# A change to a kernel

A Trainium2 kernel in raw Bass. Each change is traced through the code before it is run; then its result is given, and at the end why.

## The inputs

From the reference program:

~~~python
kernel_name = 'mk_decoder_preln_d2_seqx_r8_99a5a8'
~~~

The reference program's inputs, by name, type and shape:

~~~text
x: float32 [4, 256, 256]
ctx_2048: float32 [4, 256, 256]
itok_BxS_13_99985: int32 [4, 256]
L0_attn_Wqkv: float32 [256, 768]
L0_attn_Wo: float32 [256, 256]
L0_ffn_Wg: float32 [16, 256]
L0_ffn_W1: float32 [16, 176, 256]
L0_ffn_W3: float32 [16, 176, 256]
L0_ffn_W2: float32 [16, 256, 176]
L0_ffn_Ws1: float32 [352, 256]
L0_ffn_Ws3: float32 [352, 256]
L0_ffn_Ws2: float32 [256, 352]
L1_attn_w_qkv: float32 [768, 256]
L1_attn_w_proj: float32 [256, 256]
L1_ffn_w_gate: float32 [1024, 256]
L1_ffn_w_up: float32 [1024, 256]
L1_ffn_w_down: float32 [256, 1024]
L1_ffn_ln_weight: float32 [1024]
~~~

## The kernel

This version passes the check below. Parts that the changes do not touch are left out, as marked.

~~~python
from contextlib import ExitStack
import numpy as np
import concourse.bass as bass
from concourse import mybir
ALU = mybir.AluOpType
ACT = mybir.ActivationFunctionType
AX = mybir.AxisListType
F32 = mybir.dt.float32
F16 = mybir.dt.float16
BF16 = mybir.dt.bfloat16
I32 = mybir.dt.int32
U32 = mybir.dt.uint32
RADD = bass.bass_isa.ReduceOp.add
RMAX = bass.bass_isa.ReduceOp.max
P = 128
B, S, D = 4, 256, 256
T = B * S
KT = D // P
JT = S // P
# ... lines 20 to 22 left out
INTER, E0 = 176, 16
SHARED = 2 * INTER
MOE_ROWS = E0 * INTER + SHARED
MOE_TILES = -(-MOE_ROWS // P)
MOE_PAD = MOE_TILES * P
MOE_PAIRS = -(-MOE_TILES // 2)
E1, F1 = 4, 256
# ... lines 30 to 41 left out
ALL_MOE = B * MOE_PAIRS
MIXED = {it: (MOE_PAIRS * (it - 2), MOE_PAIRS) for it in range(2, 2 + B)}
MIXED[6] = (ALL_MOE, 2 * HASH_PAIRS)
MIXED[7] = (ALL_MOE + 2 * HASH_PAIRS, HASH_PAIRS)
MIXED[8] = (ALL_MOE + 3 * HASH_PAIRS, HASH_PAIRS)
def pair_of(n):
    return ("moe", n // MOE_PAIRS, n % MOE_PAIRS) if n < ALL_MOE else \
           ("hash", (n - ALL_MOE) // HASH_PAIRS, (n - ALL_MOE) % HASH_PAIRS)
# ... lines 50 to 57 left out
def tiles_of(n):
    return 1 if n < ALL_MOE and 2 * (n % MOE_PAIRS) + 1 == MOE_TILES else 2
# ... lines 60 to 67 left out
W_SLICES = 3 * B
# ... lines 69 to 91 left out
def gate_bank(n):
    return 4 + n % 2 if n < ALL_MOE else (4, 5, 1)[(n - ALL_MOE) % 3]
def up_bank(n):
    return 5 - n % 2 if n < ALL_MOE else gate_bank(n)
C_ID, C_QK, C_KQ, C_COS, C_SIN, C_SELH, C_PAD = 0, P, 2 * P, 3 * P, 3 * P + 32, 3 * P + 64, 3 * P + 80
C_COLS = C_PAD + 12
def constants():
    c = np.zeros((P, C_COLS), np.float32)
    r = np.arange(P)
    c[:, C_ID:C_ID + P] = np.eye(P)
    c[:, C_QK:C_QK + P] = np.where(r[None, :] > r[:, None], MASKED, 0.0)
    c[:, C_KQ:C_KQ + P] = np.where(r[:, None] > r[None, :], MASKED, 0.0)
    inv = (1.0 / np.float32(10000.0) ** (2.0 * np.arange(HD // 2, dtype=np.float32) / HD)).astype(np.float32)
    th = np.outer(np.arange(S, dtype=np.float32), inv).astype(np.float32)
    cos, sin = np.cos(th).astype(np.float32), np.sin(th).astype(np.float32)
    c[:, C_COS:C_COS + 32] = np.repeat(cos, 2, axis=1).reshape(JT, P, HD).transpose(1, 0, 2).reshape(P, 32)
    s2 = np.stack([-sin, sin], axis=-1).reshape(S, HD)
    c[:, C_SIN:C_SIN + 32] = s2.reshape(JT, P, HD).transpose(1, 0, 2).reshape(P, 32)
    for row in (0, 16, 64, 80):
# ... lines 111 to 129 stand in the diff
        def sb(name, shape, dt, at=None):
            size = int(np.prod(shape[1:])) * {F32: 4, F16: 2, BF16: 2, I32: 4}[dt]
            if at is None:
                at = cursor[0]
                cursor[0] += -(-size // 32) * 32
            t = nc.alloc_sbuf_tensor_at(name, shape, dt, offset=at)
            assert at + size <= nc.sbuf_usable_end, (name, at + size)
            return t
        def sig(name, per=1):
            return Signal(ctx.enter_context(nc.semaphore(name)), per)
        xs = sb("xs", [P, 2 * B, D], F32)
        cst = sb("cst", [P, C_COLS], F32)
        id16 = sb("id16", [P, P], F16)
# ... lines 143 to 150 left out
        c8 = sb("c8", [P, B, KT, D], F16)
        wt = sb("wt", [P, 3, TERN], F16, at=wt_at)
        assert cursor[0] >= wt_at + 3 * TERN * 2
        wt0 = sb("wt0", [P, TERN], F16)
        csw = sb("csw", [P, B, KT, 2], F32)
        ch = sb("ch", [P, B, KT, D], F16)
        cl = sb("cl", [P, B, KT, D], F16)
        wh = [sb(f"w{n}h", [P, W_COLS], F16) for n in (1, 3)]
        wl = [sb(f"w{n}l", [P, W_COLS], F16) for n in (1, 3)]
        w2h = sb("w2h", [P, W_COLS], F16)
        w2l = sb("w2l", [P, W_COLS], F16)
        stage_at = cursor[0]
        stage = sb("stage", [P, STAGES, W_SLICE], F32)
        w0s = sb("w0s", [P, 2080], F32, at=stage_at)
        hs = sb("hs", [P, 3, 512], F32, at=stage_at)
        hh = sb("hh", [P, 2, 512], F16, at=stage_at + 6144)
# ... lines 167 to 173 stand in the diff
        pk0 = sb("pk0", [P, 2, 2, 512], F32)
        pk1e = sb("pk1e", [P, 2, 512], F32)
        qst = sb("qst", [P, JT, H, 64], F16)
        kst = sb("kst", [P, JT, H, 64], F16)
# ... lines 178 to 186 left out
        yTh = sb("yTh", [P, KT, S], F16)
        yTl = sb("yTl", [P, KT, S], F16)
        ra_at = cursor[0]
# ... lines 190 to 209 left out
        qh = sb("qh", [P, JT, D], F16)
        qq = sb("qq", [P, JT, D], F16)
        lgt = sb("lgt", [P, JT, E0], F32)
        lnm = sb("lnm", [P, JT], F32)
        lex = sb("lex", [P, JT, E0], F32)
        lsm = sb("lsm", [P, JT], F32)
        lrc = sb("lrc", [P, JT], F32)
        prob = sb("prob", [P, JT, E0], F32)
# ... lines 218 to 220 left out
        gs = sb("gs", [P, JT, 4], F32)
        gs1 = sb("gs1", [P, JT, 4], F32)
        mk = sb("mk", [P, JT, 20], F32)
# ... lines 224 to 235 stand in the diff
        wms = sb("wms", [P, 5], F32)
        winv = sb("winv", [P, 5], F32)
        cam = sb("cam", [P, 16], F32)
# ... lines 239 to 242 left out
        w_at = stage_at - 6 * 2 * W_COLS
# ... lines 244 to 264 left out
        cd = sb("cd", [P, E1, KT, D], F32, at=w_at + 55616)
        ps = ctx.enter_context(nc.psum_tensor("ps", [P, 8, 512], F32))
        def bank16(n, dt=F16):
            return ps[:, n, :].bitcast(dt)
        ident = cst[:, C_ID:C_ID + P]
        def slice_of(q):
# ... lines 271 to 273 left out
            return (w1, w3, w2)[n][:, cols], high[:, cols], low[:, cols]
# ... lines 275 to 277 left out
        d_id = sig("d_id")
        d_wqkv = sig("d_wqkv")
        d_w0 = sig("d_w0")
# ... lines 281 to 286 stand in the diff
        d_out = sig("d_out", 16)
        k_pool = sig("k_pool")
        k_const = sig("k_const")
# ... lines 290 to 342 left out
        ctk_ok = sig("ctk_ok")
        lg_ex = sig("lg_ex")
        cw_T = sig("cw_T")
        cw_ok = sig("cw_ok")
        wst_hi = sig("wst_hi")
        wst_lo = sig("wst_lo")
        abs_ok = sig("abs_ok")
        p_step = sig("p_step")
        t_scale = sig("t_scale")
# ... lines 352 to 358 stand in the diff
        e_hi = sig("e_hi")
        e_lo = sig("e_lo")
        e_add = sig("e_add")
# ... lines 362 to 371 left out
        f_ev = sig("f_ev", 2)
        f_dn = sig("f_dn")
        f_add = sig("f_add")
# ... lines 375 to 380 stand in the diff
        xb = xs[:, :, :].rearrange("p (b j) d -> p b j d", b=B)
        order = [("head", 0), ("head", 1)]
        for it in range(ITS):
# ... lines 384 to 393 left out
        for it in range(ITS):
# ... lines 395 to 398 left out
        for it in range(ITS):
# ... lines 400 to 402 left out
        for it in range(ITS - 1):
# ... lines 404 to 407 left out
        def _(sp):
            sp.dma_start(xb[:, 0:1], x_v[:, 0:1]).then_inc(d_x.sem, 16)
            sp.dma_start(cst[:, :], const).then_inc(d_c.sem, 16)
            sp.dma_start(w0s[:, 0:KT * QKV], w0[:, 0:KT * QKV]).then_inc(d_wqkv.sem, 16)
            sp.dma_start(id16[:, :], ident16).then_inc(d_id.sem, 16)
            sp.dma_start(xb[:, 1:B], x_v[:, 1:B]).then_inc(d_rest.sem, 16)
            sp.dma_start(w0s[:, KT * QKV:2048], w0[:, KT * QKV:2048]).then_inc(d_w0.sem, 16)
# ... lines 415 to 431 stand in the diff
            with sp.Fori(0, B) as b:
                sp.wait_ge(f_add.sem, 2 * b + 2)
                sp.dma_start(out_v[:, bass.ds(b, 1)], xb[:, bass.ds(b, 1)]).then_inc(d_out.sem, 16)
            sp.wait_ge(d_out.sem, 16 * B)
        @block.gpsimd
        def _(g):
            def rsqrt_ln(kind, b):
# ... lines 439 to 448 left out
                if by_scalar(kind, b):
                    g.wait_ge(rstd_ok.sem, ln + 1)
                    g.tensor_tensor(nmr[:, ln % 2, :], nsh[:, ln % 2, :], rstd[:, ln % 2, :], ALU.mult).then_inc(shift_ok.sem, 1)
            def split_lo(q):
# ... lines 453 to 456 left out
                for a in range(0, W_SLICE, LOW_PIECE):
                    cols = slice(a, a + LOW_PIECE)
                    last = g.tensor_tensor(low[:, cols], stage[:, q % STAGES, cols], high[:, cols], ALU.subtract)
                last.then_inc(wst_lo.sem, 1)
            def limited(it, n):
                for par in range(2):
                    g.wait_ge(p_ok.sem, p_ok.at(it, 2 * n + par + 1))
                    part = pk1[n // 3][:, par, :].rearrange("p (h q) -> p h q", q=P) if n % 3 == 0 else \
# ... lines 465 to 470 stand in the diff
                ins.then_inc(p_step.sem, 1)
                g.wait_ge(p_step.sem, step[0])
            def ternary(n):
                g.wait_ge(abs_ok.sem, 2 * n + 3)
                stepped(g.partition_all_reduce(aall[:, 0:4], asum[:, 0:4], P, RADD))
                stepped(g.tensor_tensor(wsc[:, 0:1], aall[:, 0:1], aall[:, 1:2], ALU.add))
                if n == 0:
                    g.tensor_scalar(wms[:, 0:1], wsc[:, 0:1], 1.0 / (QKV * D), 1e-5, ALU.mult, ALU.max)
                    stepped(g.tensor_scalar(wms[:, 1:2], aall[:, 2:3], 1.0 / (D * D), 1e-5, ALU.mult, ALU.max))
                else:
                    stepped(g.tensor_scalar(wms[:, n + 1:n + 2], wsc[:, 0:1], 1.0 / (INNER * D), 1e-5, ALU.mult, ALU.max))
                ks = slice(0, 2) if n == 0 else slice(n + 1, n + 2)
                g.tensor_tensor(winv[:, ks], wms[:, ks], half[:, 2:2 + ks.stop - ks.start], ALU.pow).then_inc(t_scale.sem, 1)
                g.wait_ge(t_scale.sem, n + 1)
                parts = [(0, QKV * KT, 0), (QKV * KT, TERN, 1)] if n == 0 else [(0, TERN, n + 1)]
                w = tstage[:, :]
                for a, z, k in parts:
                    last = g.tensor_scalar(w[:, a:z], w[:, a:z], winv[:, k:k + 1], ROUND, ALU.mult, ALU.add)
                stepped(last)
                stepped(g.tensor_scalar(w, w, ROUND + 1.0, ROUND - 1.0, ALU.min, ALU.max))
                if n == 1:
                    g.wait_ge(lg_ok.sem, B)
                    g.wait_ge(xa_ok.sem, B)
                g.tensor_scalar(wt0[:, :] if n == 0 else wt[:, n - 1, :], w, -ROUND, 1.0, ALU.add, ALU.mult).then_inc(tern_q.sem, 1)
            def products(t, c):
# ... lines 496 to 501 left out
                g.tensor_tensor(fw[:, j, c * 512:(c + 1) * 512], fh[:, j, c * 512:(c + 1) * 512],
                                lnwb[:, c * 512:(c + 1) * 512], ALU.mult).then_inc(f_w.sem, 1)
# ... lines 504 to 512 left out
            def low_parts(it, j):
# ... lines 514 to 516 left out
                g.tensor_tensor(qst[:, j, :, 2 * HD:3 * HD], q, qst[:, j, :, 0:HD], ALU.subtract)
                g.tensor_tensor(kst[:, j, :, HD:2 * HD], k, kst[:, j, :, 0:HD], ALU.subtract).then_inc(qk_st.sem, 1)
            def cleared():
# ... lines 520 to 523 left out
                for vt in vts:
                    g.memset(vt[:, :, :, :], 0.0)
                g.memset(qst[:, :, :, 48:64], 0.0)
# ... lines 527 to 533 stand in the diff
            def context_maximum():
                g.wait_ge(c_amax.sem, 1)
                g.partition_all_reduce(cam2[:, :], cam[:, :], P, RMAX).then_inc(c_all.sem, 1)
            def context_split():
                g.wait_ge(c_hi.sem, 1)
                for b in range(B):
                    last = g.tensor_tensor(cl[:, b, :, :], cs[:, b, :, :], ch[:, b, :, :], ALU.subtract)
# ... lines 541 to 552 left out
            for q in range(7, W_SLICES):
                split_lo(q)
            low_parts(2, 0)
            low_parts(2, 1)
            rsqrt_ln("context", 1)
# ... lines 558 to 606 stand in the diff
            limited(6, 2)
            limited(6, 3)
            limited(6, 4)
            limited(6, 5)
            ternary(3)
# ... lines 612 to 644 left out
        def _(pe):
            def turn32(src, ready, value, bank=7):
                pe.wait_ge(ready, value)
                for kt in range(KT):
                    for j in range(JT):
                        mm = pe.transpose(ps[:, bank, kt * S + j * P:kt * S + (j + 1) * P],
                                          src[:, j, kt * P:(kt + 1) * P], ident)
                mm.then_inc(fT.sem, 1)
            def awake(bank, count):
                for _ in range(count):
                    pe.matmul(ps[:, bank, :], idb[:, :], selh[:, 0:4, :], start=True, stop=True, skip_group_check=True)
# ... lines 656 to 662 stand in the diff
                    for j in range(JT):
                        mm = pe.transpose(bank16(bank)[:, kt * S + j * P:kt * S + (j + 1) * P],
                                          src[:, j, kt * P:(kt + 1) * P], id16[:, :])
# ... lines 666 to 672 left out
            def unit(n):
                first = 8 * (n // 3)
                return ([first + 2 * i for i in range(4)], P) if n % 3 == 0 else \
                       ([first + 4 * (n % 3 - 1) + 2 * i for i in range(2)], S)
# ... lines 677 to 693 left out
            def scores_max(it, n):
# ... lines 695 to 697 left out
                if it == 0 and n == 0:
                    pe.wait_ge(k_const.sem, 1)
                    pe.wait_ge(k_pool.sem, 3)
# ... lines 701 to 716 left out
                first = max_bank(it, n)
                for par in range(2):
                    bank = ps[:, first + par, :].rearrange("p (h k) -> p h k", k=width)
# ... lines 720 to 734 left out
            def maxima_turned(it):
                pe.wait_ge(m_lo.sem, m_lo.at(it, 1))
                if 2 <= it <= B + 1:
                    pe.wait_ge(cw_ok.sem, it - 1)
# ... lines 739 to 742 left out
            def scores_exp(it, n):
# ... lines 744 to 753 left out
                first = exp_bank(it, n)
                for par in range(2):
                    if is_limited(it):
                        break
                    bank = ps[:, first + par, :].rearrange("p (h q) -> p h q", q=width)
# ... lines 759 to 822 left out
            def project(it, j):
                if it == ITS:
                    return
                if j == 0:
# ... lines 827 to 829 left out
                    if it == B:
                        pe.wait_ge(tern_q.sem, 1)
# ... lines 832 to 836 left out
                for bank, a, z in ((6, 0, 512), (7, 512, QKV)):
                    if it < B:
                        mm = three(ps[:, bank, 0:z - a], lh, ll, lambda kt: W(w0h, kt, a, z), lambda kt: W(w0l, kt, a, z))
                    else:
                        for kt in range(KT):
                            mm = pe.matmul(ps[:, bank, 0:z - a], lh(kt), wt0[:, kt * QKV + a:kt * QKV + z],
                                           start=(kt == 0), stop=(kt == 1))
                mm.then_inc(qkv_ok.sem, 1)
            def router_turned(it):
                pe.wait_ge(ctk_ok.sem, it)
# ... lines 847 to 853 stand in the diff
            def logits(b):
                pe.wait_ge(f_lo.sem, f_turn["router", b] + 1)
                s = slot_of("moe", b)
                for j in range(JT):
                    rows = slice(j * P, (j + 1) * P)
                    mm = three(ps[:, back_bank(b + 1), j * E0:(j + 1) * E0],
                               lambda kt: yah[:, s, kt, rows], lambda kt: yal[:, s, kt, rows],
                               lambda kt: WG(w0h, kt), lambda kt: WG(w0l, kt))
                mm.then_inc(lg_ok.sem, 1)
            def gate(n):
                kind, b, p = pair_of(n)
# ... lines 865 to 876 stand in the diff
                    pe.wait_ge(e_add.sem, turn - 2)
                    if turn == 2 * HASH_PAIRS + 2:
# ... lines 879 to 881 left out
                first_product(n, 0, gate_bank(n), e_a)
            def up(n):
# ... lines 884 to 890 stand in the diff
                s = slot_of(kind, b)
                for par in range(tiles_of(n)):
                    for m, (a, c) in enumerate(((0, 0), (0, 1), (1, 0))):
                        for kt in range(KT):
                            w = (wh, wl)[a][which][:, kt * MOE_PAD + (2 * p + par) * P:kt * MOE_PAD + (2 * p + par + 1) * P] \
                                if kind == "moe" else (ch, cl)[a][:, p, kt, par * P:(par + 1) * P]
# ... lines 897 to 912 stand in the diff
                if kind == "moe":
                    pe.wait_ge(e_lo.sem, n + 1)
                    if p == 0 and b:
                        pe.wait_ge(xm_ok.sem, b)
                    bank, first, final = 1, p == 0, n + 1 == pairs_upto(kind, b)
                    terms = [(hh[:, n % 2], w2h), (hh[:, n % 2], w2l), (hl[:, n % 2], w2h)]
                else:
                    pe.wait_ge(e_hb.sem, n + 1)
                    if n == ALL_MOE:
                        pe.wait_ge(d_cd.sem, 16)
                    bank, first, final = gate_bank(n), True, True
                    terms = [(hs[:, n % 3], None)]
                for par in range(last + 1):
                    for j in range(JT):
                        for m, (inner, w) in enumerate(terms):
                            w = cd[:, p, par, :] if w is None else w[:, (2 * p + par) * D:(2 * p + par + 1) * D]
                            mm = pe.matmul(ps[:, bank, j * D:(j + 1) * D],
                                           inner[:, par * S + j * P:par * S + (j + 1) * P], w,
                                           start=(first and par == 0 and j == 0 and m == 0),
                                           stop=(final and par == last and m + 1 == len(terms)),
                                           skip_group_check=True)
                mm.then_inc(e_dn.sem, 1)
            def gates(it, k):
                if k < MIXED.get(it, (0, 0))[1]:
                    gate(MIXED[it][0] + k)
            def ups(it, k):
                if k < MIXED.get(it, (0, 0))[1]:
# ... lines 940 to 947 stand in the diff
                if is_mixture(it):
                    down(MIXED[it][0] + MOE_PAIRS - 1)
            def gate_up(t, c):
# ... lines 951 to 954 left out
                if u == 0:
                    pe.wait_ge(tern_q.sem, 4)
# ... lines 957 to 970 left out
            def rounded_turned(b):
                bank = rounded_bank(b)
# ... lines 973 to 1265 left out
        def _(act):
            first_cols = KT * QKV
            def first_weights_high(part):
                cols = (slice(0, first_cols), slice(first_cols, 2080))[part]
                act.wait_ge((d_wqkv, d_w0)[part].sem, (16, 32)[part])
                act.activation(w0h[:, cols], w0s[:, cols], ACT.Copy).then_inc(w0_hi.sem, 1)
            def masks_made():
# ... lines 1273 to 1276 left out
                act.activation(selh[:, :, :], cst[:, C_SELH:C_SELH + H, None].to_broadcast([P, H, P]),
                               ACT.Copy).then_inc(k_const.sem, 1)
            def context_high():
                act.wait_ge(d_ctx.sem, 16)
                act.activation(ch[:, :, :, :], cs[:, :, :, :], ACT.Copy).then_inc(c_hi.sem, 1)
# ... lines 1282 to 1295 left out
            def split_hi(kind, b, dst, bank=7):
                act.wait_ge(fT.sem, f_turn[kind, b] + 1)
                act.activation(dst, ps[:, bank, :].rearrange("p (k t) -> p k t", k=KT), ACT.Copy).then_inc(f_hi.sem, 1)
            def output_high(it):
                split_hi("output", it, yTh[:, :, :])
            def rounded_rows(kind, b):
# ... lines 1302 to 1311 left out
                act.activation(dst[:, :, :], qf[:, :, :], ACT.Copy, bias=-ROUND).then_inc(ready.sem, 1)
            def quantised(kind, b, bank=7):
                act.wait_ge(q_T.sem, q_turn[kind, b] + 1)
                act.activation(yTh[:, :, :], bank16(bank)[:, 0:KT * S].rearrange("p (k t) -> p k t", k=KT),
                               ACT.Copy).then_inc(q_ev.sem, 1)
# ... lines 1317 to 1323 left out
            def stacks(it, j):
                if it == ITS:
                    return
                if it == 0 and j == 0:
                    act.wait_ge(k_pool.sem, 3)
# ... lines 1329 to 1337 left out
            def turned_queries(it, u):
# ... lines 1339 to 1341 left out
                act.activation(qTs[it % 2][:, 4 * u:4 * u + 4, :], bank16(6)[:, :].rearrange("p (a t) -> p a t", a=4),
                               ACT.Copy).then_inc(st_a.sem, 1)
            def turned_keys(it, u):
# ... lines 1345 to 1347 left out
                act.activation(kTs[it % 2][:, 4 * u:4 * u + 4, :], bank16(7)[:, :].rearrange("p (a t) -> p a t", a=4),
                               ACT.Copy).then_inc(st_d.sem, 1)
            def turned(it, h):
                act.wait_ge(av_ok.sem, av_ok.at(it, 2 * h + 2))
                act.activation(oTs[:, :, :], ps[:, 0, :].rearrange("p (g t) -> p g t", g=2), ACT.Copy).then_inc(oT_ok.sem, 1)
# ... lines 1353 to 1357 left out
            def maxima_turned(it):
                act.wait_ge(m_T.sem, m_T.at(it, 1))
                act.activation(mT[:, :], bank16(0, BF16)[:, 0:S], ACT.Copy).then_inc(m_ok.sem, 1)
            def exponentials(it, n):
# ... lines 1362 to 1364 left out
                for par in range(2):
                    dst = pk1[n // 3][:, par, :] if n % 3 == 0 else pk0[:, n % 3 - 1, par, :]
                    act.activation(dst, ps[:, exp_bank(it, n) + par, :], ACT.Exp,
# ... lines 1368 to 1372 left out
                    quantised("head", it)
            def router_exp(b):
                act.wait_ge(lg_d.sem, b + 1)
# ... lines 1376 to 1382 stand in the diff
                    act.wait_ge(c_done.sem, 1)
                    act.wait_ge(c_lo.sem, 1)
                act.activation(slice_of(q)[1], stage[:, q % STAGES, :], ACT.Copy).then_inc(wst_hi.sem, 1)
# ... lines 1386 to 1393 left out
            def silu_of(n):
                act.wait_ge(e_a.sem, n + 1)
                if n >= 3:
                    act.wait_ge(e_lo.sem if n - 3 < ALL_MOE else e_dn.sem, n - 2)
# ... lines 1398 to 1404 stand in the diff
                act.activation(hh[:, n % 2, 0:w], hs[:, n % 3, 0:w], ACT.Copy).then_inc(e_hi.sem, 1)
            def sil(it, k):
                first, count = MIXED.get(it, (0, 0))
                if k and is_mixture(it):
                    inner_high(first + k - 1)
                if k < count:
                    silu_of(first + k)
            def high_left(it):
                if is_mixture(it):
                    inner_high(MIXED[it][0] + MOE_PAIRS - 1)
            def rounded_turned(b):
                act.wait_ge(fr_T.sem, b + 1)
                act.activation(fyT[:, b % 2, :, :], bank16(rounded_bank(b))[:, 0:KT * S].rearrange("p (k t) -> p k t", k=KT),
                               ACT.Copy).then_inc(fr_ev.sem, 1)
# ... lines 1419 to 1437 left out
            def down(t):
                for c in range(2):
                    act.wait_ge(f_qT.sem, f_qT.at(t, c + 1))
                    act.activation(fqT[:, t % 2, 4 * c:4 * c + 4, :],
                                   ps[:, FFN_TURN + c, :].rearrange("p (c t) -> p c t", c=4),
                                   ACT.Copy, bias=-ROUND).then_inc(f_ev.sem, 1)
# ... lines 1444 to 1625 left out
        def _(dve):
            start, count = [0], [0]
            def link(ins):
                count[0] += 1
                ins.then_inc(v_step.sem, 1)
                dve.wait_ge(v_step.sem, start[0] + count[0])
            TT, TS = dve.tensor_tensor, dve.tensor_scalar
# ... lines 1633 to 1655 left out
            def normalised(kind, b, dst=y, own=True):
# ... lines 1657 to 1664 left out
                for j in range(JT):
                    last = TS(dst[:, j, :], tile_of(b % B, j), mv[:, ln % 2, j, 0:1], rstd[:, ln % 2, j:j + 1],
                              ALU.subtract, ALU.mult)
# ... lines 1668 to 1671 left out
                return xs[:, 2 * b + j, :]
            def constants_made():
                dve.wait_ge(d_c.sem, 16)
# ... lines 1675 to 1681 stand in the diff
                for e in range(1, E1):
                    last = TS(tge[:, :, e], tkf[:, :], float(e * (VOCAB // E1)), None, ALU.is_ge)
                link(last)
                TT(toh[:, :, :], tge[:, :, 0:E1], tge[:, :, 1:E1 + 1], ALU.subtract).then_inc(t_ok.sem, 1)
            def first_weights_low(part):
                a, z = ((0, KT * QKV), (KT * QKV, 2080))[part]
                dve.wait_ge(w0_hi.sem, part + 1)
                TT(w0l[:, a:z], w0s[:, a:z], w0h[:, a:z], ALU.subtract).then_inc(w0_lo.sem, 1)
# ... lines 1690 to 1709 left out
            def split_lo(kind, b, dst, high, bank=7):
                dve.wait_ge(f_hi.sem, f_turn[kind, b] + 1)
                TT(dst, ps[:, bank, :].rearrange("p (k t) -> p k t", k=KT), high, ALU.subtract).then_inc(f_lo.sem, 1)
# ... lines 1713 to 1715 left out
            def int8(kind, b, src, scales):
# ... lines 1717 to 1725 left out
                TS(sc[:, 0:2], ri[:, 0:2], 127.0, None, ALU.mult).then_inc(r_sc.sem, 1)
            def low_parts(it, j):
# ... lines 1728 to 1733 left out
                TT(kst[:, j, :, HD:2 * HD], k, kst[:, j, :, 0:HD], ALU.subtract).then_inc(qk_st.sem, 1)
            def maximum(it, n):
# ... lines 1736 to 1738 left out
                first = 8 * (n // 3) + (4 * (n % 3 - 1) if n % 3 else 0)
# ... lines 1740 to 1774 left out
            def queries_keys(it, j):
# ... lines 1776 to 1778 left out
                if it < B:
# ... lines 1780 to 1788 left out
                    TT(rr[:, j, :], rA[:, :], rB[:, :], ALU.add).then_inc(rope_ok.sem, 1)
                else:
                    TS(rr[:, j, :], ps[:, 6, :], scalh[:, it % 2, j:j + 1], None, ALU.mult).then_inc(rope_ok.sem, 1)
                dve.wait_ge(rope_ok.sem, rope_ok.at(it, j + 1))
            def router_scores(b):
# ... lines 1794 to 1796 left out
                TT(lgt[:, :, :], lg, lnm[:, :, None].to_broadcast([P, JT, E0]), ALU.add).then_inc(lg_d.sem, 1)
            def router_groups(b):
# ... lines 1799 to 1810 left out
                link(TT(gs[:, :, :], gm[:, :, 0:4], gr[:, :, 0:4], ALU.is_gt))
                link(TS(gs1[:, :, :], gs[:, :, :], -1.0, None, ALU.add))
            def router_experts(b):
                for j in range(JT):
                    last = TT(cw[:, j, :].rearrange("p (g e) -> p g e", g=4), prob[:, j, :].rearrange("p (g e) -> p g e", g=4),
                              gs[:, j, :, None].to_broadcast([P, 4, 4]), ALU.mult)
                link(last)
                for j in range(JT):
                    last = TT(mk[:, j, 0:E0].rearrange("p (g e) -> p g e", g=4), cw[:, j, :].rearrange("p (g e) -> p g e", g=4),
                              gs1[:, j, :, None].to_broadcast([P, 4, 4]), ALU.add)
                link(last)
                for j in range(JT):
                    last = dve.max(tt[:, j, :], mk[:, j, 0:E0])
                link(last)
                link(dve.tensor_copy(tt[:, :, 4:8], mk[:, :, 16:20]))
# ... lines 1826 to 1845 stand in the diff
                TT(hl[:, n % 2, 0:w], hs[:, n % 3, 0:w], hh[:, n % 2, 0:w], ALU.subtract).then_inc(e_lo.sem, 1)
            def own_added(n):
                kind, b, p = pair_of(n)
                turn = n - ALL_MOE
# ... lines 1850 to 1854 left out
                for j in range(JT):
                    last = dve.scalar_tensor_tensor(tile_of(b, j), ps[:, gate_bank(n), j * D:(j + 1) * D],
                                                    toh[:, 2 * b + j, p:p + 1], tile_of(b, j), ALU.mult, ALU.add)
                last.then_inc(e_add.sem, 1)
                dve.wait_ge(e_add.sem, turn + 1)
            def hb(it, k):
                first, count = MIXED.get(it, (0, 0))
                if k and is_mixture(it) and not (k == 8 and it < B):
                    inner_low(first + k - 1)
# ... lines 1864 to 1871 stand in the diff
                    own_added(first + k - 1)
            def experts_added(b):
                dve.wait_ge(e_dn.sem, pairs_upto("moe", b))
                TT(xj(b), xj(b), ps[:, 1, :].rearrange("p (j d) -> p j d", j=JT), ALU.add).then_inc(xm_ok.sem, 1)
                dve.wait_ge(xm_ok.sem, b + 1)
            def mixture_ended(it):
                if is_mixture(it):
                    inner_low(MIXED[it][0] + MOE_PAIRS - 1)
# ... lines 1880 to 1889 left out
            def inner(t, c):
# ... lines 1891 to 1895 left out
                dve.scalar_tensor_tensor(fh[:, j, cols], ps[:, ffn_banks(t, c)[1], :], gg[:, b % 2, 1, j:j + 1],
                                         fs[:, j, cols], ALU.mult, ALU.mult).then_inc(f_h.sem, 1)
# ... lines 1898 to 1901 left out
            def rounded(t):
# ... lines 1903 to 1910 left out
                TS(gd[:, one], gc[:, one], 127.0, rms[:, one], ALU.mult, ALU.mult).then_inc(f_g.sem, 1)
            def added(t):
                b, j = divmod(t, 2)
                dve.wait_ge(f_dn.sem, t + 1)
                dve.scalar_tensor_tensor(tile_of(b, j), ps[:, ffn_out_bank(t), 0:D], gf[:, j:j + 1], tile_of(b, j),
                                         ALU.mult, ALU.add).then_inc(f_add.sem, 1)
# ... lines 1917 to 2049 left out
            def output_added(b):
                dve.wait_ge(att_ok.sem, b + 1)
                TT(xj(b), xj(b), ps[:, 6, :].rearrange("p (j d) -> p j d", j=JT), ALU.add).then_inc(x_ok.sem, 1)
# ... lines 2053 to 2069 left out
            def context_added(b):
# ... lines 2071 to 2075 left out
                TT(xj(b), xj(b), rr[:, :, D:2 * D], ALU.add).then_inc(x_ok.sem, 1)
# ... lines 2077 to 2080 left out
            def ternary_added(it):
                b = it - B
                dve.wait_ge(att_ok.sem, it + 1)
                for j in range(JT):
                    last = dve.scalar_tensor_tensor(tile_of(b, j), ps[:, out_bank(it), j * D:(j + 1) * D], scal[:, j:j + 1],
                                                    tile_of(b, j), ALU.mult, ALU.add)
                last.then_inc(xt_ok.sem, 1)
                dve.wait_ge(xt_ok.sem, b + 1)
            moments_of("head", 0)
            constants_made()
# ... lines 2091 to 2097 stand in the diff
                low_parts(0, j)
            maximum(0, 0)
            moments_of("head", 1)
            for n in range(1, 6):
                maximum(0, n)
            maxima_low(0)
            first_norm(1)
# ... lines 2105 to 2110 stand in the diff
            last = ITS - 1
            rounded_norm(0)
            hb(last, 0)
# ... lines 2114 to 2118 left out
            inner(0, 0)
# ... lines 2120 to 2122 left out
            inner(0, 1)
# ... lines 2124 to 2179 left out
def kernel(x, ctx_2048, itok_BxS_13_99985, L0_attn_Wqkv, L0_attn_Wo, L0_ffn_Wg, L0_ffn_W1, L0_ffn_W3, L0_ffn_W2,
# ... lines 2181 to 2184 left out
    def rows(w):
        w = np.asarray(w)
        return np.ascontiguousarray(w.reshape(-1, P, w.shape[1]).transpose(1, 0, 2).reshape(P, -1))
    def padded(w):
# ... lines 2189 to 2194 stand in the diff
    arrays = {
        "x": np.asarray(x),
        "tok": np.ascontiguousarray(np.asarray(itok_BxS_13_99985).reshape(2 * B, P).T),
# ... lines 2198 to 2209 stand in the diff
            for n, a in arrays.items()}
    out = nc.dram_tensor("out_x", (B, S, D), F32, kind="ExternalOutput").ap()
    decoder(nc, out=out, **args)
    r = _run(nc, [{f"in_{n}": a for n, a in arrays.items()}], core_ids=[0])
    return r.results[0]["out_x"]
~~~

## The check

Each version is built for the chip and then run in the instruction-level simulator with its race detector on. The run must end, and the outputs must be finite and agree with the reference within bounds. A version can fail by a data race, a semaphore race, a deadlock, NaN or inf, wrong values, a read of memory that it has not written, or a refusal by the build. The simulator fills memory that was never written with NaN and refuses most reads of bytes that still belong to an earlier tile.

## Change 1, to the kernel above

~~~diff
--- before.py
+++ after.py
@@ -111,19 +111,21 @@
         c[row:row + 16, C_SELH:C_SELH + 16] = np.eye(16)
     c[:, C_PAD:C_PAD + 12] = -np.arange(2, 14, dtype=np.float32)
     return c
-def selection():
-    sel0 = np.zeros((P, MOE_PAD), np.float16)
-    for e in range(E0):
-        sel0[e, e * INTER:(e + 1) * INTER] = 1
-        sel0[16 + e, e * INTER:(e + 1) * INTER] = 1
-    sel0[32, E0 * INTER:MOE_ROWS] = 1
-    return sel0
+SHARE_PAIRS = E0 // 2
+MASKED_PAIRS = SHARE_PAIRS + (INTER - P) // 8 // 2
+def inner_order():
+    rows = [e * INTER + r for e in range(E0) for r in range(P)]
+    for t in range((INTER - P) // 8):
+        rows += [e * INTER + P + 8 * t + r for r in range(8) for e in range(E0)]
+    return rows + list(range(E0 * INTER, MOE_PAD))
+def share_turn(n):
+    return MASKED_PAIRS * (n // MOE_PAIRS) + min(n % MOE_PAIRS, MASKED_PAIRS)
 class Signal:
     def __init__(self, sem, per):
         self.sem, self.per = sem, per
     def at(self, turn, k):
         return turn * self.per + k
-def decoder(nc, x, tok, w0, wg, ctxT, w1, w3, w2, tern, lnw, const, ident16, sel0, out):
+def decoder(nc, x, tok, w0, wg, ctxT, w1, w3, w2, tern, lnw, const, ident16, out):
     ctx = ExitStack()
     with ctx:
         cursor = [-(-nc.sbuf_base // 32) * 32]
@@ -167,7 +169,12 @@
         hl = sb("hl", [P, 2, 512], F16)
         tstage = sb("tstage", [P, TERN], F32, at=stage_at + 8192)
         absj = sb("absj", [P, 1024], BF16, at=stage_at + 16384)
-        sels = sb("sels", [P, MOE_PAD], F16)
+        shs_at = cursor[0]
+        shs = sb("shs", [P, 3, 2 * S], F32)
+        ones = sb("ones", [P, JT, P], F16, at=shs_at)
+        tge = sb("tge", [P, 2 * B, E1 + 1], F32, at=stage_at + 18432)
+        tkf = sb("tkf", [P, 2 * B], F32, at=stage_at + 18432 + 160)
+        toh = sb("toh", [P, 2 * B, E1], F32, at=stage_at + 18432 + 192)
         yah = sb("yah", [P, 3, KT, S], F16)
         yal = sb("yal", [P, 3, KT, S], F16)
         qTs, kTs = zip(*[(sb(f"qT{n}", [P, H // 2, S], F16), sb(f"kT{n}", [P, H // 2, S], F16)) for n in range(2)])
@@ -224,12 +231,9 @@
         tt = sb("tt", [P, JT, 8], F32)
         mr = sb("mr", [P, JT, 20], F32)
         cw = sb("cw", [P, JT, E0], F32)
-        ctk = sb("ctk", [P, JT, P], F16)
-        cT = sb("cT", [P, T], F16)
+        ctk = sb("ctk", [P, JT, P], F32)
+        cT = sb("cT", [P, 2, S], F32)
         tki = sb("tki", [P, 2 * B], I32)
-        tkf = sb("tkf", [P, 2 * B], F32)
-        tge = sb("tge", [P, 2 * B, E1 + 1], F32)
-        toh = sb("toh", [P, 2 * B, E1], F32)
         asum = sb("asum", [P, 8], F32)
         aall = sb("aall", [P, 8], F32)
         wsc = sb("wsc", [P, 5], F32)
@@ -281,6 +285,8 @@
         d_ctx = sig("d_ctx")
         d_sel = sig("d_sel")
         d_wst = [sig(f"d_wst{n}", 16) for n in range(STAGES)]
+        d_sh = [sig(f"d_sh{n}", 16) for n in range(3)]
+        d_shw = sig("d_shw", 16)
         d_ts = sig("d_ts", 16)
         d_lnw = sig("d_lnw")
         d_cd = sig("d_cd")
@@ -352,7 +358,6 @@
         tern_q = sig("tern_q")
         e_a = sig("e_a")
         e_b = sig("e_b")
-        e_c = sig("e_c")
         e_sil = sig("e_sil")
         e_hb = sig("e_hb")
         e_hc = sig("e_hc")
@@ -375,6 +380,7 @@
         fr_ok = sig("fr_ok")
         fr_T = sig("fr_T")
         fr_ev = sig("fr_ev")
+        shares = nc.dram_tensor("shares", (B, E0 * S), F32, kind="Internal").ap()
         block = ctx.enter_context(nc.Block())
         x_v = x.rearrange("b (j p) d -> p b j d", p=P)
         out_v = out.rearrange("b (j p) d -> p b j d", p=P)
@@ -415,17 +421,31 @@
             sp.dma_start(w0s[:, 2048:2080], wg).then_inc(d_w0.sem, 16)
             sp.dma_start(cs[:, :, :, :], ctxT).then_inc(d_ctx.sem, 16)
             sp.dma_start(tki[:, :], tok).then_inc(d_sel.sem, 16)
-            sp.dma_start(sels[:, :], sel0).then_inc(d_sel.sem, 16)
             sp.wait_ge(w0_lo.sem, 2)
             for q in range(W_SLICES):
                 if q >= STAGES:
                     sp.wait_ge(wst_lo.sem, q - STAGES + 1)
                 sp.dma_start(stage[:, q % STAGES, :], slice_of(q)[0]).then_inc(d_wst[q % STAGES].sem, 16)
-            sp.wait_ge(wst_lo.sem, W_SLICES)
-            for n in range(4):
-                if n:
-                    sp.wait_ge(tern_q.sem, n)
+            def ternary(n):
+                sp.wait_ge(*((tern_q.sem, n) if n else (wst_lo.sem, W_SLICES)))
                 sp.dma_start(tstage[:, :], tern[:, n * TERN:(n + 1) * TERN]).then_inc(d_ts.sem, 16)
+            def shares_out(b):
+                sp.wait_ge(cw_ok.sem, b + 1)
+                sp.dma_start(shares[b].rearrange("(e t) -> e t", e=E0), cT[0:E0, b % 2, :]).then_inc(d_shw.sem, 16)
+                sp.wait_ge(d_shw.sem, 16 * b + 16)
+            def shares_in(b, p):
+                u = SHARE_PAIRS * b + p
+                if u >= 3:
+                    sp.wait_ge(e_hc.sem, share_turn(MOE_PAIRS * ((u - 3) // SHARE_PAIRS) + (u - 3) % SHARE_PAIRS) + 1)
+                sp.dma_start(shs[:, u % 3, :], shares[b:b + 1, 2 * S * p:2 * S * (p + 1)].to_broadcast([P, 2 * S])).then_inc(
+                    d_sh[u % 3].sem, 16)
+            ternary(0)
+            for b in range(B):
+                shares_out(b)
+                for p in range(SHARE_PAIRS):
+                    shares_in(b, p)
+                    if (b, p) in ((1, 3), (2, 7), (3, 7)):
+                        ternary(b)
             sp.wait_ge(xm_ok.sem, B)
             sp.dma_start(cd[:, :, :, :], ctxT).then_inc(d_cd.sem, 16)
             sp.dma_start(lnwb[:, :], lnw[None, :].to_broadcast([P, INNER])).then_inc(d_lnw.sem, 16)
@@ -465,6 +485,18 @@
                         pk0[:, n % 3 - 1, par, :].rearrange("p (h q) -> p h q", q=S)[:, :, 0:P]
                     g.affine_select(part, part, [[0, 4 if n % 3 == 0 else 2], [1, P]], ALU.is_ge, 0.0, base=0,
                                     channel_multiplier=-1).then_inc(pm_ok.sem, 1)
+            def times_share(n):
+                kind, b, p = pair_of(n)
+                g.wait_ge(e_sil.sem, n + 1)
+                mine = hs[:, n % 3, :].rearrange("p (k t) -> p k t", k=2)
+                if p < SHARE_PAIRS:
+                    u = SHARE_PAIRS * b + p
+                    g.wait_ge(d_sh[u % 3].sem, 16 * (u // 3) + 16)
+                    share = shs[:, u % 3, :].rearrange("p (k t) -> p k t", k=2)
+                else:
+                    g.wait_ge(cw_ok.sem, b + 1)
+                    share = cT[:, b % 2, None, :].to_broadcast([P, 2, S])
+                g.tensor_tensor(mine, mine, share, ALU.mult).then_inc(e_hc.sem, 1)
             step = [0]
             def stepped(ins):
                 step[0] += 1
@@ -527,7 +559,7 @@
                 g.memset(kst[:, :, :, 48:64], 0.0)
                 g.memset(asum[:, :], 0.0)
                 g.memset(mtok[:, :, :, :], 0.0)
-                g.memset(ctk[:, :, :], 1.0).then_inc(k_pool.sem, 1)
+                g.memset(ones[:, :, :], 1.0).then_inc(k_pool.sem, 1)
                 g.wait_ge(k_pool.sem, 1)
                 for vt in vts:
                     g.memset(vt[:, :, :, HD:HD + 1], 1.0).then_inc(k_pool.sem, 1)
@@ -558,49 +590,93 @@
             rsqrt_ln("head", 3)
             rsqrt_ln("router", 1)
             limited(2, 0)
+            times_share(0)
             limited(2, 1)
+            times_share(1)
+            times_share(2)
             limited(2, 2)
+            times_share(3)
             limited(2, 3)
+            times_share(4)
             limited(2, 4)
             limited(2, 5)
             ternary(0)
             low_parts(3, 0)
             low_parts(3, 1)
+            times_share(5)
+            times_share(6)
+            times_share(7)
             rsqrt_ln("context", 2)
+            times_share(8)
+            times_share(9)
+            times_share(10)
             limited(3, 0)
+            times_share(13)
             rsqrt_ln("head", 4)
             rsqrt_ln("router", 2)
             limited(3, 1)
+            times_share(14)
+            times_share(15)
             limited(3, 2)
+            times_share(16)
             limited(3, 3)
+            times_share(17)
             limited(3, 4)
             limited(3, 5)
             low_parts(4, 0)
             low_parts(4, 1)
+            times_share(18)
+            times_share(19)
+            times_share(20)
             rsqrt_ln("context", 3)
+            times_share(21)
+            times_share(22)
+            times_share(23)
             limited(4, 0)
+            times_share(26)
             rsqrt_ln("head", 5)
             rsqrt_ln("router", 3)
             limited(4, 1)
+            times_share(27)
+            times_share(28)
             limited(4, 2)
+            times_share(29)
             limited(4, 3)
+            times_share(30)
             limited(4, 4)
             limited(4, 5)
             ternary(1)
             low_parts(5, 0)
             low_parts(5, 1)
+            times_share(31)
+            times_share(32)
+            times_share(33)
+            times_share(34)
             rsqrt_ln("tail", 0)
+            times_share(35)
+            times_share(36)
             limited(5, 0)
+            times_share(39)
             rsqrt_ln("head", 6)
             limited(5, 1)
+            times_share(40)
+            times_share(41)
             limited(5, 2)
+            times_share(42)
             limited(5, 3)
+            times_share(43)
             limited(5, 4)
             limited(5, 5)
             ternary(2)
             low_parts(6, 0)
             low_parts(6, 1)
+            times_share(44)
+            times_share(45)
+            times_share(46)
+            times_share(47)
             rsqrt_ln("tail", 1)
+            times_share(48)
+            times_share(49)
             limited(6, 0)
             rsqrt_ln("head", 7)
             limited(6, 1)
@@ -656,7 +732,7 @@
             def awake_first(bank, count):
                 pe.wait_ge(k_pool.sem, 1)
                 for _ in range(count):
-                    pe.matmul(ps[:, bank, 0:2 * P], ctk[:, 0, :], ctk[:, :, :], start=True, stop=True, skip_group_check=True)
+                    pe.matmul(ps[:, bank, 0:2 * P], ones[:, 0, :], ones[:, :, :], start=True, stop=True, skip_group_check=True)
             def turn16(src, ready, value, bank=7):
                 pe.wait_ge(ready.sem, value)
                 for kt in range(KT):
@@ -847,7 +923,7 @@
                 if not is_mixed(it):
                     pe.wait_ge(mx_ok.sem, mx_ok.at(it + 1, 12))
                 for j in range(JT):
-                    mm = pe.transpose(bank16(0)[:, j * P:(j + 1) * P], ctk[:, j, :], id16[:, :])
+                    mm = pe.transpose(ps[:, 0, j * P:(j + 1) * P], ctk[:, j, :], ident)
                 mm.then_inc(cw_T.sem, 1)
             def router_norm_turned(b):
                 turn32(yr, ya_ok.sem, ya_turn["router", b] + 1, bank=0)
@@ -865,12 +941,11 @@
                 turn = n - ALL_MOE
                 if n == 0:
                     pe.wait_ge(wst_lo.sem, W_SLICES)
-                    pe.wait_ge(d_sel.sem, 32)
                 if kind == "moe":
                     if n:
                         pe.wait_ge(e_hb.sem, n)
                 elif turn < 2:
-                    pe.wait_ge(e_hc.sem, ALL_MOE)
+                    pe.wait_ge(e_hb.sem, ALL_MOE)
                 elif turn == 2:
                     pe.wait_ge(xm_ok.sem, B)
                 else:
@@ -884,7 +959,7 @@
                 kind, b, p = pair_of(n)
                 if kind == "moe":
                     if n:
-                        pe.wait_ge(e_hc.sem, n)
+                        pe.wait_ge(e_sil.sem, n)
                     first_product(n, 1, up_bank(n), e_b)
             def first_product(n, which, bank, ready):
                 kind, b, p = pair_of(n)
@@ -897,16 +972,6 @@
                             mm = pe.matmul(ps[:, bank, par * S:(par + 1) * S], w, (yah, yal)[c][:, s, kt, :],
                                            start=(m == 0 and kt == 0), stop=(m == 2 and kt == KT - 1))
                 mm.then_inc(ready.sem, 1)
-            def spread(n):
-                kind, b, p = pair_of(n)
-                if kind == "hash":
-                    return
-                pe.wait_ge(e_sil.sem, n + 1)
-                for par in range(tiles_of(n)):
-                    mm = pe.matmul(ps[:, gate_bank(n), par * S:(par + 1) * S],
-                                   sels[:, (2 * p + par) * P:(2 * p + par + 1) * P],
-                                   cT[:, b * S:(b + 1) * S], start=True, stop=True)
-                mm.then_inc(e_c.sem, 1)
             def down(n):
                 kind, b, p = pair_of(n)
                 last = tiles_of(n) - 1
@@ -940,8 +1005,6 @@
                     up(MIXED[it][0] + k)
             def outs(it, k):
                 first, count = MIXED.get(it, (0, 0))
-                if k < count:
-                    spread(first + k)
                 if 0 < k <= count and (k < MOE_PAIRS or not is_mixture(it)):
                     down(first + k - 1)
             def down_left(it):
@@ -1376,7 +1439,9 @@
                 act.activation(lex[:, :, :], lgt[:, :, :], ACT.Exp).then_inc(lg_ex.sem, 1)
             def router_turned(b):
                 act.wait_ge(cw_T.sem, b + 1)
-                act.activation(cT[:, b * S:(b + 1) * S], bank16(0)[:, 0:S], ACT.Copy).then_inc(cw_ok.sem, 1)
+                if b >= 2:
+                    act.wait_ge(e_hc.sem, MASKED_PAIRS * (b - 1))
+                act.activation(cT[:, b % 2, :], ps[:, 0, 0:S], ACT.Copy).then_inc(cw_ok.sem, 1)
             def slices(q):
                 act.wait_ge(d_wst[q % STAGES].sem, 16 * (q // STAGES) + 16)
                 if q == 6:
@@ -1398,7 +1463,7 @@
                 w = tiles_of(n) * S
                 act.activation(hs[:, n % 3, 0:w], ps[:, gate_bank(n), 0:w], ACT.Silu).then_inc(e_sil.sem, 1)
             def inner_high(n):
-                act.wait_ge(e_hc.sem, n + 1)
+                act.wait_ge(e_hb.sem, n + 1)
                 if n >= 2:
                     act.wait_ge(e_dn.sem, n - 1)
                 w = tiles_of(n) * S
@@ -1675,7 +1740,7 @@
                 dve.tensor_copy(gm[:, :, 4:12], cst[:, None, C_PAD:C_PAD + 8].to_broadcast([P, JT, 8]))
                 dve.tensor_copy(mk[:, :, 16:20], cst[:, None, C_PAD:C_PAD + 4].to_broadcast([P, JT, 4]))
             def token_experts():
-                dve.wait_ge(d_sel.sem, 32)
+                dve.wait_ge(d_sel.sem, 16)
                 dve.memset(tge[:, :, 0:1], 1.0)
                 dve.memset(tge[:, :, E1:E1 + 1], 0.0)
                 link(dve.tensor_copy(tkf[:, :], tki[:, :]))
@@ -1826,20 +1891,21 @@
                 for j in range(JT):
                     last = dve.match_replace(mr[:, j, :], tt[:, j, :], mk[:, j, :], 0.0)
                 link(last)
-                link(TT(cw[:, :, :], mk[:, :, 0:E0], mr[:, :, 0:E0], ALU.subtract))
-                link(dve.tensor_copy(ctk[:, :, 0:E0], cw[:, :, :]))
-                TT(ctk[:, :, E0:2 * E0], cw[:, :, :], ctk[:, :, 0:E0], ALU.subtract).then_inc(ctk_ok.sem, 1)
+                if b:
+                    dve.wait_ge(cw_T.sem, b)
+                for j in range(JT):
+                    last = TT(ctk[:, j, :].rearrange("p (r e) -> p r e", e=E0), mk[:, j, None, 0:E0].to_broadcast([P, 8, E0]),
+                              mr[:, j, None, 0:E0].to_broadcast([P, 8, E0]), ALU.subtract)
+                last.then_inc(ctk_ok.sem, 1)
             def times_up(n):
-                dve.wait_ge(e_sil.sem, n + 1)
                 if n < ALL_MOE:
                     dve.wait_ge(e_b.sem, n + 1)
+                if n < ALL_MOE and n % MOE_PAIRS < MASKED_PAIRS:
+                    dve.wait_ge(e_hc.sem, share_turn(n) + 1)
+                else:
+                    dve.wait_ge(e_sil.sem, n + 1)
                 w = tiles_of(n) * S
                 TT(hs[:, n % 3, 0:w], hs[:, n % 3, 0:w], ps[:, up_bank(n), 0:w], ALU.mult).then_inc(e_hb.sem, 1)
-            def times_share(n):
-                dve.wait_ge(e_hb.sem, n + 1)
-                dve.wait_ge(e_c.sem, n + 1)
-                w = tiles_of(n) * S
-                TT(hs[:, n % 3, 0:w], hs[:, n % 3, 0:w], ps[:, gate_bank(n), 0:w], ALU.mult).then_inc(e_hc.sem, 1)
             def inner_low(n):
                 dve.wait_ge(e_hi.sem, n + 1)
                 w = tiles_of(n) * S
@@ -1864,8 +1930,7 @@
                 if k < count:
                     times_up(first + k)
             def hc(it, k):
-                if MIXED.get(it, (ALL_MOE, 0))[0] < ALL_MOE and k < MIXED[it][1]:
-                    times_share(MIXED[it][0] + k)
+                return
             def own(it, k):
                 first, count = MIXED.get(it, (0, 0))
                 if first >= ALL_MOE and 0 < k <= count:
@@ -2091,7 +2156,6 @@
             first_weights_low(0)
             first_low(0)
             queries_keys(0, 0)
-            token_experts()
             context_amax()
             queries_keys(0, 1)
             for j in range(JT):
@@ -2105,6 +2169,7 @@
             for it in range(B):
                 phase_a(it)
                 phase_b0(it)
+            token_experts()
             for it in range(B, ITS - 1):
                 phase_a(it)
                 phase_b1(it)
@@ -2189,6 +2254,7 @@
         w = np.concatenate([np.asarray(a) for a in w])
         return np.concatenate([w, np.zeros((MOE_PAD - MOE_ROWS, w.shape[1]), w.dtype)])
     ctx = np.asarray(ctx_2048)
+    inner = inner_order()
     w1 = padded([np.asarray(L0_ffn_W1).reshape(E0 * INTER, D), L0_ffn_Ws1])
     w3 = padded([np.asarray(L0_ffn_W3).reshape(E0 * INTER, D), L0_ffn_Ws3])
     w2 = padded([np.asarray(L0_ffn_W2).transpose(0, 2, 1).reshape(E0 * INTER, D), np.asarray(L0_ffn_Ws2).T])
@@ -2198,12 +2264,12 @@
         "w0": np.concatenate([rows(L0_attn_Wqkv), rows(L0_attn_Wo)], axis=1),
         "wg": rows(np.asarray(L0_ffn_Wg).T),
         "ctxT": np.ascontiguousarray(ctx.transpose(0, 2, 1).reshape(B, KT, P, D).transpose(2, 0, 1, 3)),
-        "w1": rows(w1.T), "w3": rows(w3.T), "w2": rows(w2),
+        "w1": rows(w1[inner].T), "w3": rows(w3[inner].T), "w2": rows(w2[inner]),
         "tern": np.concatenate([rows(np.asarray(L1_attn_w_qkv).T), rows(np.asarray(L1_attn_w_proj).T),
                                 rows(np.asarray(L1_ffn_w_gate).T), rows(np.asarray(L1_ffn_w_up).T),
                                 rows(np.asarray(L1_ffn_w_down).T)], axis=1),
         "lnw": np.asarray(L1_ffn_ln_weight),
-        "const": constants(), "ident16": np.eye(P, dtype=np.float16), "sel0": selection(),
+        "const": constants(), "ident16": np.eye(P, dtype=np.float16),
     }
     nc = _bacc.Bacc("TRN2", target_bir_lowering=False, num_devices=1, dynamic_dma_scratch_size=1024)
     args = {n: nc.dram_tensor(f"in_{n}", a.shape, mybir.dt.from_np(a.dtype), kind="ExternalInput").ap()
~~~

### Trace

1. Hunks in order.
- `selection()` goes; `inner_order`, `share_turn`, `SHARE_PAIRS` and `MASKED_PAIRS` arrive.
- SBUF: `sels` becomes `shs`, with `ones` laid on it; `tge/tkf/toh` move to `stage_at + 18432`; `ctk` and `cT` become F32.
- Semaphores: `d_sh[3]` and `d_shw` added, `e_c` removed. DRAM: `shares`.
- SP: the ternary loads interleave with share DMAs.
- Pool: `times_share`, with 44 calls, and a memset of `ones`.
- PE: `awake_first` reads `ones`; F32 router transpose in bank 0; `spread` removed; waits in `gate` and `up` altered.
- ACT: `cT` copy gains a wait; `inner_high` waits on `e_hb`.
- DVE: `d_sel` 16, `ctk` writes, `times_up`, `hc`, and the place of `token_experts`.
- Host: weights permuted by `inner`.

2. Constants. MOE_ROWS = 2816+352 = 3168, so MOE_TILES 25, MOE_PAD 3200, MOE_PAIRS 13, ALL_MOE 52. SHARE_PAIRS = 8, MASKED_PAIRS = 8+48/8/2 = 11. `inner_order` gives 2048 + 6·128 = 2816, plus 384 tail rows, total 3200. Tiles 0..15 hold one expert each; tiles 16..21 hold partition 16r+e for expert e; tiles 22..24 are shared, so pairs 11 and 12 need no share. Rows of w1, w3 and w2 take the same permutation, so the sum is unchanged.

3. Are the shares right? `ctk[:, j, :]` is `mk - mr` repeated 8 times over 16 experts, so the transpose puts expert e on partitions 16r+e, as pairs 8..10 need. `cT[0:E0, b % 2, :]` is 16×256, flattened into 4096 of `shares[b]`. Pair p reads `2 * S * p` to `2 * S * (p + 1)`: experts 2p and 2p+1, in the k, t order of `hs`. All 128 columns of `ctk` are written, so losing its memset leaves no NaN. The old column of ones served shared tiles, which are no longer multiplied. The values hold.

4. Overwriting `ctk` and `cT`. For b=1, `dve.wait_ge(cw_T.sem, b)` holds the write until transpose 0 is done. For b=2, ACT waits `e_hc` ≥ 11, that is `times_share(10)`, the last reader of slot 0. The DMA reading slot 0 precedes it too: SP waits `d_shw`, issues `shares_in`, and Pool waits `d_sh`. At b=3 the count is 22, `times_share(23)`. Closed for both readers.

5. Count of `e_hc`. Pool calls are 0..10, 13..23, 26..36, 39..49, each once and rising. `share_turn(13)` = 11, `share_turn(36)` = 32, `share_turn(49)` = 43, so `share_turn(n) + 1` is exactly the position of n. Pairs 11, 12, 24, 25, 37, 38, 50, 51 and the hash pairs take the `e_sil` branch.

6. Slots of `shs`. u=3 waits `e_hc` ≥ 1, u=11 waits on pair 13 (value 12), u=31 on pair 43 (value 38). `d_sh[u % 3]` at u=8 needs 48, from u=2, 5, 8. One DMA per slot is in flight, so partial increments cannot mix, the hazard of shared DMA semaphores in the Trainium skill's DMA page. The `shares` read follows `sp.wait_ge(d_shw.sem, 16 * b + 16)`; the full increment means landed.

7. Does `ones` collide with slot 0? It takes 512 bytes of it. Pool writes it and `k_pool` releases PE. The first `shares_in` follows `cw_ok` 1, which follows `cw_T` from PE. The TensorE page says matmuls complete in program order, so any earlier `awake_first` would have finished. Its name and `k_pool` wait fit the start.

8. PSUM banks 4 and 5. `up(1)` writes bank 4, the gate bank of pair 0; it waits `e_sil` ≥ 1, after ACT read it, and nothing reads that bank again with `spread` gone. `gate(1)` writes bank 5, up bank of pair 0, after `e_hb` ≥ 1. For hash turns 0 and 1, `e_hb` ≥ 52 covers both banks; an old wait for `e_hc` 52 could never be met with 44, and this line replaces it. The F32 transpose widens bank 0 use to 1024 bytes; `ps[:, 0, 0:S]` is read before `cw_ok`, which `maxima_turned` awaits.

9. `hs`. ACT writes, Pool multiplies after `e_sil`, DVE multiplies after `e_hc`, ACT reads after `e_hb`, DVE reads after `e_hi`. The next silu of that slot waits `e_lo` ≥ n-2, covering inner_low(n-3). Each link is a semaphore, and Pool touches SBUF only, with a zero-step middle dimension in the masked case.

10. `tge/tkf/toh`. `hs` ends at 6144, `hh` at 8192, `absj` at 18432, and the new three at 18432+160+32+128 = 18752. W_COLS is 2·3200, so 12 slices over three matrices give 1600 columns, 6400 bytes; three stages would reserve 19200 (STAGES is left out). Could `token_experts` race the staging? It runs on DVE after iterations 0..3; `times_up` there has waited on `e_hc`, hence on Pool after all of its `split_lo`, and PE gates await `wst_lo` 12. `toh` is needed only from iteration 6. `d_sel` now has one DMA, 16. Closed, on printed lines.

11. Deadlock on SP. `ternary(1)` follows `shares_in(1, 3)`, needing `times_share(13)` and `tern_q` 1; Pool's `ternary(0)` precedes that call. `ternary(2)` follows (2,7), needing pair 30, printed before Pool's `ternary(1)`; pairs 31..33 have their shares already issued. (3,7) needs pair 43, before Pool's `ternary(2)`. No cycle there.

12. Deadlock on Pool. `times_share(5)` stands behind `low_parts(3, 1)`, while DVE's `times_up(5)` needs it. Whether DVE makes the iteration-3 queries before pair 5 is in left-out phase lines. The placement follows the printed `k == 8 and it < B`: context at pair 8 in iterations 2 and 3, tail after pair 8 from 4 on. ACT's `e_hc` 11 for router 2 needs only pairs of iteration 2.

13. Space: -256 +512 +0 -320 = -64 bytes. Semaphores rise by three.

14. Weighing. No fault is met in the printed lines. The riskiest new access is the reuse of `cT[:, b % 2]`, closed by `act.wait_ge(e_hc.sem, MASKED_PAIRS * (b - 1))`. The residual risk is a queue cycle through the Pool order of step 12. A pass is expected.

Verdict before the run: it passes the check (chance of passing: 77 in 100).

### Result

The version passed the check.

## Why change 1 passed

A near version deadlocked:

~~~text
DeadlockException: Deadlock detected!
simulate(): machine quiescent with 21 timeline(s) still parked — deadlock:
  core 0 I-281: parked on SemWait { wait: SyncWait { sync_type: semaphore, id: 183, ant_name: Some("tern_q"), wait_mode: sem_ge_imm, wait_value: Some(3), wait_reg: None }, receive_overhead_ns: 0 }
  core 0 I-4493: parked on SemWait { wait: SyncWait { sync_type: semaphore, id: 158, ant_name: Some("pm_ok"), wait_mode: sem_ge_imm, wait_value: Some(46), wait_reg: None }, receive_overhead_ns: 12 }
[cut]
~~~

From that version to this one:

~~~diff
--- before.py
+++ after.py
@@ -445,5 +445,5 @@
                 for p in range(SHARE_PAIRS):
                     shares_in(b, p)
-                    if (b, p) in ((1, 3), (2, 7), (3, 3)):
+                    if (b, p) in ((1, 3), (2, 7), (3, 7)):
                         ternary(b)
             sp.wait_ge(xm_ok.sem, B)
~~~

The place where this could most easily break is SP's single queue, which mixes the share loads with the `tern` loads. `ternary(3)` first waits for `tern_q` to reach 3, and Pool raises that in its own `ternary(2)`. On Pool that call stands after `times_share(43)`, so every share Pool multiplies up to there must be issued before SP waits. The line that keeps this right is `if (b, p) in ((1, 3), (2, 7), (3, 7)):`.

Pair 43 is b = 3, p = 4, so it uses u = 28. In the near version SP ran `ternary(3)` right after `shares_in(3, 3)`, u = 27. SP then held u = 28 back until `tern_q` 3, while Pool waited on `d_sh` for u = 28 before reaching `ternary(2)`.

The message fits. The I-281 wait is `tern_q` 3, likely SP's `ternary(3)`. The `pm_ok` 46 wait is likely for `limited(5, 4)`: three iterations give 36 increments, `limited(5, 0)` to `limited(5, 3)` reach 44, and 45 and 46 come from the call right after `times_share(43)`.

In the passing version `shares_in(3, 7)`, u = 31, needs only `e_hc` 38, which is `times_share(43)` itself. The rule, two in-order streams waiting on each other, comes from the code and the message.

The trace in hindsight. The forecast was right. Step 11 decided it: it placed pair 43 before Pool's `ternary(2)` and found (3,7) safe, though it did not show that an earlier place such as (3,3) closes a cycle. Recounted: 44 Pool calls, `share_turn(49)` = 43, `e_hc` 38 for u = 31, minus 64 bytes, three more semaphores.

Step 12 rested on left-out DVE phase lines; the run settles that its possible queue cycle does not occur in the simulator. Step 10 leaned on the left-out STAGES; the pass shows no fault there. A chip run is not run.

To carry over. When one DMA queue interleaves loads for a consumer with loads gated on that consumer's later progress, check that every load the consumer needs before raising the gate is issued ahead of the gated wait.
